# A change to a kernel

A Trainium2 kernel in raw Bass. Each change is traced through the code before it is run; then its result is given, and at the end why.

## The inputs

The reference program's inputs, by name, type and shape:

~~~text
L0_attn_x: float32 [1, 4096, 256]
L0_attn_w_in: float32 [512, 256]
L0_attn_b_in: float32 [512]
L0_attn_A: float32 [256, 64]
L0_attn_Bm: float32 [256, 64]
L0_attn_Cm: float32 [256, 64]
L0_attn_Dv: float32 [256]
L0_attn_w_out: float32 [256, 256]
L0_attn_b_out: float32 [256]
L0_attn_g_norm: float32 [256]
L0_ffn_wg: float32 [256, 8]
L0_ffn_w1: float32 [8, 256, 1024]
L0_ffn_b1: float32 [8, 1024]
L0_ffn_w2: float32 [8, 1024, 256]
L0_ffn_b2: float32 [8, 256]
L1_attn_Wq_down: float32 [256, 1024]
L1_attn_Wk_down: float32 [256, 1024]
L1_attn_Wv_down: float32 [256, 1024]
L1_attn_Wq_up_c: float32 [64, 8]
L1_attn_Wq_up_e: float32 [64, 8]
L1_attn_Wk_up_c: float32 [64, 8]
L1_attn_Wk_up_e: float32 [64, 8]
L1_attn_Wv_up: float32 [64, 16]
L1_attn_Wc: float32 [256, 256]
L1_ffn_input_ids: int32 [2, 128]
L1_ffn_gate_w: float32 [16, 256]
L1_ffn_gate_b: float32 [16]
L1_ffn_w13: float32 [16, 256, 256]
L1_ffn_w2: float32 [16, 256, 128]
L1_ffn_w13_s: float32 [256, 256]
L1_ffn_w2_s: float32 [256, 128]
~~~

## The kernel

This version passes the check below. Parts that the changes do not touch are left out, as marked.

~~~python
from contextlib import ExitStack
import concourse.bass as bass
from concourse import mybir
P = 128
ACT = mybir.ActivationFunctionType
ALU = mybir.AluOpType
AX = mybir.AxisListType
F32 = mybir.dt.float32
BF16 = mybir.dt.bfloat16
U32 = mybir.dt.uint32
F32R = mybir.dt.float32r
T = 4096
D = 256
DH = D // P
TS = 2
TP = T // TS
# ... lines 17 to 21 left out
LEN = TP // CHUNKS
WARM = 20
BL = 12
# ... lines 25 to 29 left out
CAP = K_MOE * ((T + E_MOE - 1) // E_MOE)
# ... lines 31 to 33 left out
HIGH, LOW = 0, 1
# ... lines 35 to 38 left out
    def __init__(self, sem, base=0):
        self.sem, self.base, self.n = sem, base, 0
# ... lines 41 to 44 left out
def project_in(nc, k, a):
    with ExitStack() as ctx:
        sb, sem = k.sbuf(ctx), k.stage_sem
# ... lines 48 to 61 left out
        ab_in, csum, copied, a_copied = (sem(n) for n in ("ab_in", "csum_ready", "csum_copied", "a_copied"))
# ... lines 63 to 65 left out
        block = ctx.enter_context(nc.Block())
# ... lines 67 to 88 left out
        def _(pool):
            pool.memset(k.ident[:, :], 0.0).then_inc(const_ready, 1)
            pool.memset(k.ones[:, :], 1.0).then_inc(const_ready, 1)
            pool.memset(k.eps[:, 0:1], RMS_EPS).then_inc(const_ready, 1)
            pool.memset(k.eps[:, 1:2], LN_EPS).then_inc(const_ready, 1)
            pool.memset(k.zeros[:, :], 0.0).then_inc(k.zeros_ready, 1)
            pool.wait_ge(const_ready, 4)
            pool.affine_select(out=k.ident[:, :], in_=k.ident[:, :], compare_op=ALU.not_equal, fill=1.0,
                               base=0, pattern=[[-1, P]], channel_multiplier=1).then_inc(const_ready, 1)
            pool.wait_ge(const_ready, 5)
            pool.wait_ge(copied, 1)
            for s in range(0, NS, 16):
                pool.tensor_tensor(diag[:, s:s + 16, :], k.ident[:, :].unsqueeze(1).to_broadcast([P, 16, P]),
                                   k.csum[:, 0, s:s + 16].unsqueeze(2).to_broadcast([P, 16, P]), ALU.mult).then_inc(k.diags, 1)
# ... lines 103 to 163 left out
        def _(act):
            act.wait_ge(const_ready, 5)
            for c in range(NC):
                act.wait_ge(meansq, c + 1)
                if c >= 2:
                    act.wait_ge(scaled, DH * (c - 1))
                act.activation(rms[:, c % 2, :], ps[:, c, :], ACT.Sqrt, bias=k.eps[:, 0:1], scale=1.0 / D).then_inc(root, 1)
            for c in range(NC):
                cols = slice(c * CH, (c + 1) * CH)
                for e in range(2 * DH):
                    act.wait_ge(projected, 2 * DH * c + e + 1)
                    if e < DH:
                        act.activation(k.xpT[:, e, WARM + c * CH:WARM + (c + 1) * CH], ps[:, 6 + e, :], ACT.Identity, bias=b[:, e:e + 1]).then_inc(drained, 1)
                    else:
                        n = c * DH + e - DH
                        if n >= 2:
                            act.wait_ge(gated, n - 1)
                        act.activation(sig[:, n % 2, :], ps[:, 4 + n % 2, :], ACT.Sigmoid, bias=b[:, e:e + 1]).then_inc(sigmoid, 1)
def scan_chunks(nc, k, a):
# ... lines 183 to 190 left out
    with ExitStack() as ctx:
        sb, sem = k.sbuf(ctx), k.stage_sem
# ... lines 193 to 204 left out
        block = ctx.enter_context(nc.Block())
# ... lines 206 to 266 left out
        def _(pool):
            def products(B, slot):
                pool.wait_ge(xs_ready, B + 1)
                for t in range(BL):
                    for i in range(NG):
                        n = NG * BL * B + NG * t + i
                        if not isinstance(n, int) or n >= NG * RING_X:
                            pool.wait_ge(u_ready, n - NG * RING_X + 1)
                        halves, states = GROUPS[i]
                        out = part(xb[:, t % RING_X], i).rearrange("p h s c -> p h c s")
                        shape = list(out.shape)
                        x = xs[:, slot, halves, :, t].unsqueeze(3).to_broadcast(shape)
                        b = k.B[:, halves, states].unsqueeze(2).to_broadcast(shape)
                        pool.tensor_tensor(out, x, b, ALU.mult).then_inc(xb_ready, 1)
            for B in range(3):
                products(B, B % 2)
            with pool.Fori(0, (NB - 3) // 2) as i:
                for j in range(2):
                    products(2 * i + 3 + j, (3 + j) % 2)
        @block.scalar
        def _(act):
            def slab(B, slot):
                src = k.xpT[:, :, bass.ds(B * BL, TP)].rearrange("p h (c l) -> p h c l", l=LEN)[:, :, :, 0:BL]
# ... lines 290 to 312 left out
        def _(pe):
            pe.wait_ge(k.diags, 4)
            def outputs(B, j):
                pe.wait_ge(h_ready, NG * BL * (B + 1))
                for s in range(NS):
                    last = pe.matmul(ps[:, 1 + j, 0:BL * DH * CHUNKS], diag[:, s, :],
                                     hist[:, j, :, :, :].rearrange("p t h (s c) -> p (t h) s c", s=NS)[:, :, s, :],
                                     start=(s == 0), stop=(s == NS - 1))
                last.then_inc(y_done, 1)
            for B in range(B0, NLOOP):
                if B >= B0 + 2:
                    pe.wait_ge(y_taken, B - B0 - 1)
                outputs(B, B % 2)
            with pe.Fori(0, (NB - NLOOP) // 2) as i:
                for j in range(2):
                    pe.wait_ge(y_taken, 2 * i + NLOOP + j - B0 - 1)
                    outputs(2 * i + NLOOP + j, (NLOOP + j) % 2)
            pe.wait_ge(counted, 1)
            pe.matmul(ps[:, 7, 0:1], k.ones[:, :], count[:, :], start=True, stop=True).then_inc(summed, 1)
# ... lines 332 to 334 left out
        block = loc.enter_context(nc.Block())
        @block.sync
        def _(sp):
            sp.dma_start(k.xpT[:, :, WARM:WARM + TP], a["x_proj"].rearrange("(h p) t -> p h t", p=P)).then_inc(back, 16)
            sp.wait_ge(back, 16)
def scan_steps(nc, k, a):
    U = 8
    with ExitStack() as ctx:
        sb, sem = k.sbuf(ctx), k.stage_sem
# ... lines 344 to 349 left out
        zeroed, x_slab, ha_ready, u_ready, h_ready, y_ready, y_saved = (sem("seq_" + n) for n in (
            "zeroed", "x_slab", "ha_ready", "u_ready", "h_ready", "y_ready", "y_saved"))
        block = ctx.enter_context(nc.Block())
# ... lines 353 to 385 left out
        def _(act):
            with act.Fori(0, TP // U) as i:
                for t in range(U):
                    act.wait_ge(u_ready, i * U + t + 1)
                    act.activation(h[:, t % 2, :, :], u[:, t % 2, :, :], ACT.Tanh).then_inc(h_ready, 1)
# ... lines 391 to 396 left out
class Norm:
# ... lines 398 to 400 left out
    def stats(self, dve, g):
        k = self.k
        added, aggregated, _, _, _ = k.ln_sems
        for n in range(g * LNG, (g + 1) * LNG):
            dve.bn_stats(k.stats[:, n, :], k.stream[:, n, :]).then_inc(added, 1)
        for n in range(g * LNG, (g + 1) * LNG):
            dve.wait_ge(added, NT * self.turn + n + 1)
# ... lines 408 to 411 left out
        _, aggregated, root, _, _ = k.ln_sems
# ... lines 413 to 415 left out
    def apply(self, dve, g):
        k = self.k
        _, _, root, inv, normed = k.ln_sems
# ... lines 419 to 421 left out
        for n in range(g * LNG, (g + 1) * LNG):
            last = dve.tensor_scalar(k.stream[:, n, :], k.stream[:, n, :], k.moments[:, n, 0:1], k.rstd[:, n:n + 1],
                                     ALU.subtract, ALU.mult)
        last.then_inc(normed, 1)
# ... lines 426 to 432 stand in the diff
        sb, sem = k.sbuf(ctx), k.stage_sem
        w = sb("w_out_sb", [P, DH, D])
# ... lines 435 to 438 left out
        loaded, wg_in, z_ready, projected, added = (sem("po_" + n) for n in ("loaded", "wg_in", "z", "proj", "added"))
        x_in = [sem(f"po_x_in{g}") for g in range(NG_LN)]
        turned, copied, l_done, l_copied, scored = (sem("route_" + n) for n in ("turned", "copied", "l_done", "l_copied", "scored"))
        ps = k.psum
        block = ctx.enter_context(nc.Block())
        @block.sync
        def _(sp):
            for g in range(NG_LN):
                rows = slice(g * LNG // 2, (g + 1) * LNG // 2)
                sp.dma_start(k.stream[:, :, :].rearrange("p (i j) c -> p i (j c)", j=2)[:, rows, :],
                             a["x"].rearrange("(i p j) c -> p i (j c)", p=P, j=2)[:, rows, :]).then_inc(x_in[g], 16)
                if g == 0:
# ... lines 451 to 460 stand in the diff
            for c in range(NC):
                cols = slice(c * CH, (c + 1) * CH)
# ... lines 463 to 465 left out
            for i in range(NPAIR):
# ... lines 467 to 470 left out
                dve.tensor_tensor(pair, pair, ps[:, i % 4, 0:D].unsqueeze(1).to_broadcast([P, 2, D]), ALU.add).then_inc(added, 1)
                g = (i + 1) * 2 // LNG - 1
                if (i + 1) * 2 % LNG == 0:
                    dve.wait_ge(added, i + 1)
# ... lines 475 to 479 left out
        def _(act):
            def copy(g):
                if g >= 2:
                    act.wait_ge(l_done, g - 1)
                for h in range(DH):
                    act.wait_ge(turned, DH * g + h + 1)
                    act.activation(xt[:, g % 2, h, :], ps[:, 4 + h, :], ACT.Copy).then_inc(copied, 1)
            def scores(g):
                act.wait_ge(l_done, g + 1)
                act.activation(logits_T[:, g * CH:(g + 1) * CH], ps[0:E_MOE, 6, :], ACT.Copy).then_inc(l_copied, 1)
            for g in range(NG_LN + 3):
                if g < NG_LN:
                    norm.root(act, g)
                if 2 <= g < NG_LN + 2:
                    copy(g - 2)
                if g >= 3:
                    scores(g - 3)
        @block.tensor
        def _(pe):
# ... lines 499 to 515 left out
            for i in range(NPAIR):
                pe.wait_ge(z_ready, DH * (i * P // CH + 1))
                if i >= 4:
                    pe.wait_ge(added, i - 3)
# ... lines 520 to 537 left out
def make_indices(nc, k):
    with ExitStack() as loc:
        iota_i = k.sbuf(loc)("iota_i", [P, 16], mybir.dt.int32)
        made, tri = k.sem("iota_made"), k.sem("tri_made")
        block = loc.enter_context(nc.Block())
        @block.gpsimd
        def _(pool):
            pool.iota(iota_i[:, :], pattern=[[1, 16]], base=0, channel_multiplier=0).then_inc(made, 1)
            pool.memset(k.before[:, :], 1.0).then_inc(tri, 1)
            pool.wait_ge(tri, 1)
            pool.affine_select(out=k.before[:, :], in_=k.before[:, :], compare_op=ALU.is_ge, fill=0.0,
                               base=-1, pattern=[[1, P]], channel_multiplier=-1).then_inc(tri, 1)
        @block.vector
# ... lines 551 to 557 stand in the diff
        top = sb("route_top", [P, NT, 8])
        top_i = sb("route_top_i", [P, NT, 8], U32)
# ... lines 560 to 567 left out
        row = sb("route_row", [P, K_MOE, NT])
        step, prefixed, gap, put_ready = (sem("route_" + n) for n in ("step", "prefixed", "gap", "put_ready"))
# ... lines 570 to 590 stand in the diff
        def _(dve):
            s = Steps(step)
# ... lines 593 to 614 left out
            dve.tensor_tensor(k.gate[:, 0, :], top[:, :, 1], top[:, :, 0], ALU.subtract).then_inc(gap, 1)
# ... lines 616 to 644 left out
def experts(nc, k, a):
    ST = CAP // P
    HT = HID // P
# ... lines 648 to 651 left out
    with ExitStack() as ctx:
        sb, sem = k.sbuf(ctx), k.stage_sem
# ... lines 654 to 657 left out
        xe = sb("xe_sb", [P, ST, D])
        xeT = sb("xeT_part", [P, 2, DH, CAP], F32R)
        hid = sb("hid_f32", [P, 2, CH])
        hT = sb("hT_part", [P, 2, HT, CAP], F32R)
        ye = sb("ye_sb", [P, ST, D])
# ... lines 663 to 665 left out
        b_in, b1_ready, x_in, w1_in, w2_in, w1_high, w1_low, w2_high, w2_low = (sem("moe_" + n) for n in (
            "biases", "b1_ready", "x_in", "w1_in", "w2_in", "w1_high", "w1_low", "w2_high", "w2_low"))
# ... lines 668 to 673 stand in the diff
                body(e, True)
            body(E_MOE - 1, False)
        @block.sync
        def _(sp):
# ... lines 678 to 681 left out
            def load_x(e):
                sp.dma_start(xe[:, :, :], a["inbox"][bass.ds(e * CAP, CAP), :].rearrange("(s p) d -> p s d", p=P)).then_inc(x_in, 16)
            sp.dma_start(b1[:, :, :], a["b1_T"].rearrange("p (e t) -> p e t", t=HT)).then_inc(b_in, 16)
# ... lines 685 to 690 stand in the diff
                sp.wait_ge(turned, NQ * e + NQ)
                load_x(e + 1)
# ... lines 693 to 697 left out
        def _(pe):
            def transposes(e, q):
# ... lines 700 to 705 left out
                last.then_inc(turned, 1)
            def body(e, more):
# ... lines 708 to 718 left out
                for u in range(NY):
# ... lines 720 to 722 left out
                    for s in (2 * u, 2 * u + 1):
                        for t in range(HT):
                            for n, (hp, wp) in enumerate(SPLIT):
                                last = pe.matmul(ps[:, 6 + u % 2, (s % 2) * D:(s % 2 + 1) * D], hT[:, hp, t, s * P:(s + 1) * P],
                                                 w2[:, wp, t, :], start=(t == 0 and n == 0), stop=(t == HT - 1 and n == 2))
# ... lines 728 to 733 stand in the diff
        @block.scalar
        def _(act):
            act.sem_inc(hid_high, 4)
            def split_w1(e):
                act.wait_ge(w1_in, 16 * e + 16)
                act.activation(w1[:, HIGH, :, :], w1_raw[:, :, :], ACT.Copy).then_inc(w1_high, 1)
            def split_x(e, q):
                h, g = q // (ST // G), q % (ST // G)
                act.wait_ge(turned, NQ * e + q + 1)
                act.activation(xeT[:, HIGH, h, g * CH:(g + 1) * CH], ps[:, q % 2, :], ACT.Copy).then_inc(x_high, 1)
            def body(e, more):
                act.wait_ge(b1_ready, e + 1)
                for m in range(NM):
# ... lines 747 to 749 left out
                    act.activation(hid[:, m % 2, :], ps[:, 2 + m % 4, :], ACT.Relu, bias=b1e[:, t:t + 1]).then_inc(relued, 1)
                    act.activation(hT[:, HIGH, t, c * CH:(c + 1) * CH], ps[:, 2 + m % 4, :], ACT.Relu, bias=b1e[:, t:t + 1]).then_inc(hid_high, 1)
                    if m == 1:
                        act.wait_ge(w2_in, 16 * e + 16)
                        act.activation(w2[:, HIGH, :, :], w2_raw[:, :, :], ACT.Copy).then_inc(w2_high, 1)
                if more:
                    split_w1(e + 1)
# ... lines 757 to 770 stand in the diff
            def split_x(e, q):
                h, g = q // (ST // G), q % (ST // G)
                dve.wait_ge(x_high, NQ * e + q + 1)
                dve.tensor_tensor(xeT[:, LOW, h, g * CH:(g + 1) * CH], ps[:, q % 2, :],
                                  xeT[:, HIGH, h, g * CH:(g + 1) * CH].bitcast(F32), ALU.subtract).then_inc(x_low, 1)
            def body(e, more):
                for m in range(NM):
# ... lines 778 to 780 left out
                    dve.tensor_tensor(hT[:, LOW, t, c * CH:(c + 1) * CH], hid[:, m % 2, :],
                                      hT[:, HIGH, t, c * CH:(c + 1) * CH].bitcast(F32), ALU.subtract).then_inc(hid_low, 1)
# ... lines 783 to 796 left out
        def _(pool):
# ... lines 798 to 804 left out
            def split_w1(e):
                pool.wait_ge(w1_high, e + 1)
                pool.tensor_tensor(w1[:, LOW, :, :], w1_raw[:, :, :], w1[:, HIGH, :, :].bitcast(F32), ALU.subtract).then_inc(w1_low, 1)
            def body(e, more):
                pool.wait_ge(w2_high, e + 1)
                pool.tensor_tensor(w2[:, LOW, :, :], w2_raw[:, :, :], w2[:, HIGH, :, :].bitcast(F32), ALU.subtract).then_inc(w2_low, 1)
# ... lines 811 to 813 left out
                pool.dma_start(a["outbox"][bass.ds(e * CAP, CAP), :].rearrange("(s p) d -> p s d", p=P), ye[:, :, :]).then_inc(y_out, 16)
# ... lines 815 to 818 left out
NH = 16
HD = D // NH
HE = HD // 2
LAT = 64
NCH = T // CH
QT = CH // P
NSPLIT = 3
# ... lines 826 to 844 stand in the diff
            for w, (c, e) in enumerate(((a["wq_up_c"], a["wq_up_e"]), (a["wk_up_c"], a["wk_up_e"]))):
# ... lines 846 to 865 stand in the diff
                               k.psum[:, w, c * D:(c + 1) * D].rearrange("p (h r d) -> p r h d", h=NH, r=2), ACT.Copy)
        act.activation(full[:, 2, :, :], k.psum[:, 2, :].rearrange("p (c n) -> p c n", c=DH), ACT.Copy).then_inc(copied, 1)
        act.wait_ge(copied, 1)
        act.activation(wfold[:, HIGH, :, :, :], full[:, :, :, :], ACT.Copy).then_inc(high, 1)
        for w in range(2):
            for c in range(DH):
                src = full[:, w, c, P:].rearrange("p (i j) -> p i j", j=2)
                dst = rot[:, w, c, :].rearrange("p (i j) -> p i j", j=2)
                act.activation(dst[:, :, 0], src[:, :, 1], ACT.Copy, scale=-1.0)
                last = act.activation(dst[:, :, 1], src[:, :, 0], ACT.Copy)
# ... lines 876 to 886 stand in the diff
        sp.wait_ge(low, 2)
        sp.dma_start(a["rot_parts"], wrot[:, :, :, :, :].rearrange("p s w h d -> p (s w h d)").bitcast(F32)).then_inc(k.fold_saved, 16)
        sp.wait_ge(k.fold_saved, 32)
    return {"load": load, "zeros": zeros, "tensor": tensor, "scalar": scalar, "lows": lows, "store": store}
def combine_and_project(nc, k, a):
# ... lines 892 to 898 stand in the diff
        sb, sem = k.sbuf(ctx), k.stage_sem
        xT = sb("x2_T", [P, 2, DH, XR * CH], F32R)
# ... lines 901 to 905 left out
        parts = sb("qk_split", [P, 2, 2, 2, CH], F32R)
        fetched = [sem(f"fetched{r}") for r in range(R)]
        first, added, turned, x_high, x_low = (sem("combine_" + n) for n in ("first", "added", "turned", "high", "low"))
# ... lines 909 to 911 left out
        projected, high, low = ([sem(f"qkv_{n}{r}") for r in (PLAIN, ROT)] for n in ("projected", "high", "low"))
        v_ones = sem("qkv_v_ones")
        stored = [[sem(f"qkv_stored{r}{b}") for b in (0, 1)] for r in (PLAIN, ROT)]
        ps = k.psum
        def columns(part, i):
            at = i % (2 * XR) * 2 * P
# ... lines 918 to 920 left out
        def bank(m, r, rot=0):
            return m % 2 if r == PLAIN else 2 + 2 * (m % 2) + rot
# ... lines 923 to 926 left out
        block = ctx.enter_context(nc.Block())
        @block.sync
        def _(sp):
            def store(m):
                c, w = m // 2, m % 2
                for r in (PLAIN, ROT):
                    sp.wait_ge(low[r], m + 1)
# ... lines 934 to 940 stand in the diff
                if c >= 2:
                    sp.wait_ge(t2_ready, 2 * (c - 1))
                for dst, src in ((cos, a["cos_T"]), (sin, a["sin_T"])):
                    sp.dma_start(dst[:, c % 2, :], src[:, c * CH:(c + 1) * CH]).then_inc(t_in[c % 2], 16)
                if c >= 1:
                    store(2 * c - 2)
                    store(2 * c - 1)
            store(NU - 2)
            store(NU - 1)
            for r in (PLAIN, ROT):
# ... lines 951 to 953 left out
        def _(pool):
            def gather(n):
                if n >= R:
                    pool.wait_ge(added, n - R + 1)
# ... lines 958 to 961 left out
            def low_rot(m):
                pool.wait_ge(high[ROT], m + 1)
                pool.tensor_tensor(parts[:, ROT, m % 2, LOW, :], rest[:, m % 2, :], parts[:, ROT, m % 2, HIGH, :].bitcast(F32),
                                   ALU.subtract).then_inc(low[ROT], 1)
# ... lines 966 to 968 left out
            pool.memset(k.v[:, :, :, HD:HD + 1], 1.0).then_inc(v_ones, 1)
# ... lines 970 to 978 left out
        def _(pe):
# ... lines 980 to 985 left out
            def turn(i):
# ... lines 987 to 989 left out
                for h in range(DH):
                    for j in range(2):
                        at = (h * 2 + j) * P
                        last = pe.transpose(ps[:, 7, at:at + P], k.stream[:, 2 * i + j, h * P:(h + 1) * P], k.ident[:, :])
                last.then_inc(turned, 1)
            def plain(m):
                c, w = m // 2, m % 2
                pe.wait_ge(x_low, 2 * c + 2)
                if m >= 2:
                    pe.wait_ge(low[PLAIN], m - 1)
                project(ps[:, bank(m, PLAIN), :], k.wfold, 0, w, slice(c % XR * CH, (c % XR + 1) * CH)).then_inc(projected[PLAIN], 1)
            def rotated(m):
# ... lines 1002 to 1006 left out
                project(ps[:, bank(m, ROT, 1), :], k.wrot, 0, w, cols).then_inc(projected[ROT], 1)
            def values(m):
                if m >= 1:
                    pe.wait_ge(v_copied, m)
                for n in (2 * m, 2 * m + 1):
                    at = n % (XR * QT) * P
                    for i, (wp, xp) in enumerate(SPLIT):
                        for h in range(DH):
                            last = pe.matmul(v_bank(n), xT[:, xp, h, at:at + P], k.wfold[:, wp, 2, h, :],
                                             start=(i == 0 and h == 0), stop=(i == 2 and h == DH - 1))
                last.then_inc(v_done, 1)
            for j in range(TURN, NU + QKV):
                i, m = j - TURN, j - QKV
                if m == 0:
                    pe.wait_ge(fold_in, 32)
# ... lines 1022 to 1031 stand in the diff
                act.wait_ge(turned, i + 1)
                if i >= 2 * XR:
                    act.wait_ge(v_done, 2 * (i // 2 - XR + 1))
                for h in range(DH):
                    last = act.activation(columns(HIGH, i)[:, h], turn_bank(h), ACT.Copy)
                last.then_inc(x_high, 1)
            def high_part(m, r):
                act.wait_ge(projected[PLAIN] if r == PLAIN else rotated, m + 1)
                if m >= 2:
                    act.wait_ge(stored[r][m % 2], 32 * (m // 2))
                value = ps[:, bank(m, PLAIN), :] if r == PLAIN else rest[:, m % 2, :]
                act.activation(parts[:, r, m % 2, HIGH, :], value, ACT.Copy).then_inc(high[r], 1)
            def v_copy(m):
                act.wait_ge(v_done, m + 1)
                act.activation(k.v[:, 2 * m:2 * m + 2, :, 0:HD], ps[:, 6, :].rearrange("p (n e d) -> p n e d", n=2, d=HD), ACT.Copy).then_inc(v_copied, 1)
# ... lines 1047 to 1051 left out
            for j in range(NU + QKV):
                i, m, g = j - TURN, j - QKV, j // 2 - 1
                if j % 2 == 0 and 0 <= g < NG_LN:
# ... lines 1055 to 1068 stand in the diff
            def add(n, c):
                if c == 0:
# ... lines 1071 to 1073 left out
                dve.scalar_tensor_tensor(k.stream[:, n, :], got[:, n % R, c, :], k.gate[:, c, n:n + 1], k.stream[:, n, :],
                                         ALU.mult, ALU.add).then_inc(added if c else first, 1)
            def turn(i):
                dve.wait_ge(x_high, i + 1)
                for h in range(DH):
                    last = dve.tensor_tensor(columns(LOW, i)[:, h], turn_bank(h), columns(HIGH, i)[:, h].bitcast(F32), ALU.subtract)
                last.then_inc(x_low, 1)
            def low_part(m):
                dve.wait_ge(high[PLAIN], m + 1)
                dve.tensor_tensor(parts[:, PLAIN, m % 2, LOW, :], ps[:, bank(m, PLAIN), :], parts[:, PLAIN, m % 2, HIGH, :].bitcast(F32),
                                  ALU.subtract).then_inc(low[PLAIN], 1)
            def rope(m):
# ... lines 1086 to 1089 left out
                if m >= 2:
                    dve.wait_ge(low[ROT], m - 1)
# ... lines 1092 to 1131 left out
SROWS = 3 * HD
MROWS = 2
# ... lines 1134 to 1147 left out
def attention_plan():
# ... lines 1149 to 1157 left out
    av_end, o_copied, folded, landed = {}, 0, {}, {}
# ... lines 1159 to 1193 left out
        can = []
# ... lines 1195 to 1223 left out
        start, _, kind, x = min((c for c in can if c[0] <= soonest + SOON), key=lambda c: c[1])
# ... lines 1225 to 1258 left out
def attention(nc, k, a):
    units, rows = attention_units()
    plan_pe, plan_act, plan_dve, _ = attention_plan()
# ... lines 1262 to 1278 left out
    with ExitStack() as ctx:
        sb, sem = k.sbuf(ctx), k.stage_sem
# ... lines 1281 to 1303 left out
        block = ctx.enter_context(nc.Block())
        def load_first(eng, dst, w, parts, c):
            cols = slice(2 * CH * c, 2 * CH * (c + 1))
            for j in range(2):
                for r, part in enumerate(parts):
                    at = 64 * j + r * HD
# ... lines 1310 to 1312 left out
        def _(sp):
            def load(p):
# ... lines 1315 to 1317 left out
                for j in range(2):
                    e = 2 * p + j
                    for dst, w, parts in ((q, 0, (HIGH, LOW, HIGH)), (kk, 1, (HIGH, HIGH, LOW))):
                        for r, part in enumerate(parts):
                            at = 64 * j + r * HD
                            sp.dma_start(dst[at:at + HD, b, :].bitcast(F32),
                                         a["qk_rows"][w, part, e].rearrange("r x t -> (r x) t")).then_inc(qk_in[b], 16)
            def maxima(n):
# ... lines 1326 to 1331 left out
                for j in range(2):
                    at = 64 * j + SROWS
# ... lines 1334 to 1337 left out
            for b in range(2):
                for j in range(2):
                    at = 64 * j + SROWS
# ... lines 1341 to 1349 left out
        def _(pool):
# ... lines 1351 to 1363 left out
            def normalize(n):
                p, (qa, qb) = n // 4, SEGMENTS[n]
                at = 32 * (p % 4)
# ... lines 1367 to 1396 left out
        def _(pe):
            pe.wait_ge(consts, 18)
            pe.wait_ge(cleared, 2)
            def scores(s):
# ... lines 1401 to 1412 left out
                for j in heads:
                    at = slice(64 * j, 64 * j + SROWS)
                    last = pe.matmul(ps[:, bank_of_S(s, j), 0:width], q[at, b, i * P:(i + 1) * P], kk[at, b, mm * CH:mm * CH + width],
                                     start=True, stop=not diag)
                if diag:
                    for h in range(2):
                        for j in heads:
                            at = slice(64 * j, 64 * j + 64)
                            last = pe.matmul(ps[:, bank_of_S(s, j), width - P:width], iden[h][at, :], mask[h][at, :], start=False, stop=(h == 1))
                last.then_inc(s_done, 1)
            def scores_T(t):
# ... lines 1424 to 1436 left out
                at = slice(64 * j, 64 * j + SROWS + MROWS)
                last = pe.matmul(ps[:, bank, o:CH], kk[at, b, kt * P:(kt + 1) * P],
                                 q[at, b, qc * CH + o:(qc + 1) * CH], start=True, stop=not diag)
                if diag:
                    at = slice(64 * j, 64 * j + 64)
# ... lines 1442 to 1444 left out
            def values(g):
                pe.wait_ge(taken, slots["ST", 2 * GROUP * (g + 1) - 1] + 1)
                for u in range(GROUP * g, GROUP * (g + 1)):
                    n, qc, kt = units[u]
                    c = chunk_of[n, SEGMENTS[n].index(qc)]
                    if kt == 0 and c:
                        pe.wait_ge(o_copied, c)
                    for j in range(2):
                        for half in range(2):
                            lo = max(0, max(0, kt - QT * qc) * P - HALF * half)
                            if lo < HALF:
                                at = 32 * (2 * j + half)
                                last = pe.matmul(ps[at:at + HD + 1, 7, lo:HALF], k.v[:, kt, 2 * (n // 4) + j, :],
                                                 pt[:, u % RING_P, j, HALF * half + lo:HALF * (half + 1)],
                                                 start=(kt == 0), stop=(kt == QT * qc + 1 + 2 * half))
                last.then_inc(av_done, 1)
# ... lines 1461 to 1502 left out
        def _(dve):
# ... lines 1504 to 1511 left out
            def finish(n):
                now = m[:, n % 2, :, :]
                high, low = (nm[:, n % 2, 0:32].rearrange("p (j s x) -> p j s x", j=2, s=2)[:, :, part, :] for part in (HIGH, LOW))
# ... lines 1515 to 1538 left out
def project_attention(nc, k, a, xT):
    norm = Norm(k)
    PAIRS_LN = LNG // 2
    with ExitStack() as ctx:
        sb, sem = k.sbuf(ctx), k.stage_sem
        wc = sb("wc_sb", [P, DH, D])
        loaded, projected, added = (sem("pa_" + n) for n in ("loaded", "projected", "added"))
        x_turned, high, low = (sem("x3_" + n) for n in ("turned", "high", "low"))
        ps = k.psum
        block = ctx.enter_context(nc.Block())
        @block.sync
        def _(sp):
            sp.dma_start(wc[:, :, :], a["wc"].rearrange("(h p) e -> p h e", p=P)).then_inc(loaded, 16)
        @block.tensor
        def _(pe):
            def turn(g):
                norm.wait(pe, g)
                for i in range(g * PAIRS_LN, (g + 1) * PAIRS_LN):
                    if i >= 2:
                        pe.wait_ge(low, i - 1)
                    for h in range(DH):
                        for j in range(2):
                            at = (h * 2 + j) * P
# ... lines 1562 to 1576 left out
        def _(act):
            def turn(g):
                for i in range(g * PAIRS_LN, (g + 1) * PAIRS_LN):
                    act.wait_ge(x_turned, i + 1)
                    act.activation(xT[:, HIGH, :, i * 2 * P:(i + 1) * 2 * P],
                                   ps[:, 2 + i % 2, :].rearrange("c (h t) -> c h t", h=DH), ACT.Copy).then_inc(high, 1)
            for n in range(NT):
                if n % LNG == 2 and n // LNG >= 1:
                    norm.root(act, n // LNG - 1)
                if n % LNG == 3 and n // LNG >= 2:
                    turn(n // LNG - 2)
            norm.root(act, NG_LN - 1)
            turn(NG_LN - 2)
            turn(NG_LN - 1)
# ... lines 1591 to 1615 left out
INTER = 128
# ... lines 1617 to 1619 left out
        sb, sem = k.sbuf(ctx), k.stage_sem
# ... lines 1621 to 1635 left out
        block = ctx.enter_context(nc.Block())
        @block.sync
        def _(sp):
            sp.dma_start(wg[:, :, :], a["gate_w_T"].rearrange("(h p) e -> p h e", p=P)).then_inc(loaded, 16)
            sp.dma_start(gb[:, :], a["gate_b"].partition_broadcast(P)).then_inc(loaded, 16)
        @block.tensor
        def _(pe):
            pe.wait_ge(w_split, 2)
            for c in range(NCH):
                if c >= 4:
                    pe.wait_ge(l_copied, c - 3)
                for n, (wp, xp) in enumerate(SPLIT):
                    for h in range(DH):
                        last = pe.matmul(ps[0:NE, c % 4, :], wg_part[:, wp, h, :], xT[:, xp, h, c * CH:(c + 1) * CH],
                                         start=(n == 0 and h == 0), stop=(n == 2 and h == DH - 1))
                last.then_inc(l_chunk, 1)
            for n in range(NT):
                pe.wait_ge(l_copied, n // QT + 1)
                last = pe.transpose(ps[:, 4, n * NE:(n + 1) * NE], logits_T[:, n * P:(n + 1) * P], k.ident[0:NE, 0:NE])
            last.then_inc(logits, 1)
        @block.scalar
        def _(act):
            act.wait_ge(loaded, 32)
            act.activation(wg_part[:, HIGH, :, :], wg[:, :, :], ACT.Copy).then_inc(w_split, 1)
            for c in range(NCH):
                act.wait_ge(l_chunk, c + 1)
                act.activation(logits_T[:, c * CH:(c + 1) * CH], ps[0:NE, c % 4, :], ACT.Copy).then_inc(l_copied, 1)
            act.wait_ge(logits, 1)
            act.activation(scores[:, :, :], ps[:, 4, :].rearrange("p (n e) -> p n e", e=NE), ACT.Sigmoid).then_inc(scored, 1)
# ... lines 1665 to 1691 left out
def swiglu_experts(nc, k, a, xT, out):
# ... lines 1693 to 1695 left out
    with ExitStack() as ctx:
        sb, sem = k.sbuf(ctx), k.stage_sem
# ... lines 1698 to 1701 left out
        hid = sb("hidden_f32", [P, 2, CH])
        hT = sb("hidden_T", [P, 2, 2, CH], F32R)
        w_in, w_high, w_low, stored = (sem("sw_" + n) for n in ("w_in", "w_high", "w_low", "stored"))
        up_done, sig_done, t_done, full, high, low, down_done, added = (sem("sw_" + n) for n in (
            "up", "sig", "t", "full", "high", "low", "down", "added"))
        ps = k.psum
        block = ctx.enter_context(nc.Block())
# ... lines 1709 to 1721 left out
        def _(sp):
            def load(e):
                sp.wait_ge(w_low, e + 1)
                sp.dma_start(w_raw[:, 0:WCOLS].rearrange("p (h f) -> p h f", h=DH),
                             a["w13_T"][bass.ds(e * D, D), :].rearrange("(h p) f -> p h f", p=P)).then_inc(w_in, 16)
                sp.dma_start(w_raw[:, WCOLS:], a["w2_T"][bass.ds(e * INTER, INTER), :]).then_inc(w_in, 16)
            with sp.Fori(0, NEX) as e:
                load(e)
            for c in range(NCH):
                norm.wait(sp, c)
                tiles = slice(c * QT // 2, (c + 1) * QT // 2)
                sp.dma_start(out.rearrange("(i p j) c -> p i (j c)", p=P, j=2)[:, tiles, :],
                             k.stream[:, :, :].rearrange("p (i j) c -> p i (j c)", j=2)[:, tiles, :]).then_inc(stored, 16)
            sp.wait_ge(stored, 16 * NCH)
        @block.tensor
        def _(pe):
            pe.sem_inc(down_done, 2)
            def up(e, b, c):
# ... lines 1740 to 1743 left out
                for half in range(2):
                    for n, (wp, xp) in enumerate(SPLIT):
                        for h in range(DH):
                            at = h * 2 * INTER + half * INTER
# ... lines 1748 to 1794 left out
        def _(pool):
            def weights(e, b):
                pool.wait_ge(w_high, e + 1)
                pool.tensor_tensor(w_part[:, b, LOW, :], w_raw[:, :], w_part[:, b, HIGH, :].bitcast(F32), ALU.subtract).then_inc(w_low, 1)
            pool.sem_inc(w_low, 1)
            weights(0, 0)
            with pool.Fori(0, NE // 2) as i:
                weights(2 * i + 1, 1)
                weights(2 * i + 2, 0)
# ... lines 1804 to 1841 left out
def build_program(nc, a, out):
    with ExitStack() as ctx:
# ... lines 1844 to 1849 left out
        k.sem = lambda name: nc.alloc_semaphore(name=name)
        k.sbuf = lambda c: (lambda name, shape, dt=F32: c.enter_context(nc.sbuf_tensor(name, shape, dt)))
        sb = k.sbuf(ctx)
        k.psum = ctx.enter_context(nc.psum_tensor("psum", [P, 8, CH], F32))
# ... lines 1854 to 1856 left out
        k.zeros = sb("zeros", [P, D])
# ... lines 1858 to 1867 left out
        k.before = sb("before", [P, P])
        k.gate = sb("gate", [P, K_MOE, NT])
        k.take = sb("take", [P, K_MOE, NT], U32)
# ... lines 1871 to 1876 stand in the diff
        build_attention(nc, k, a, out)
def build_attention(nc, k, a, out):
    with ExitStack() as ctx:
        sb = k.sbuf(ctx)
        a["qk_rows"] = nc.dram_tensor("qk_rows", [2, 2, NH, 2, HE, T], F32).ap()
        a["max_parts"] = nc.dram_tensor("max_parts", [4, 32, P], F32).ap()
        a["o_raw"] = nc.dram_tensor("o_raw", [NSEG, 2, P, HALF], F32).ap()
        a["o_inv"] = nc.dram_tensor("o_inv", [NSEG, 2 * QT * HALF], F32).ap()
        k.v = sb("v_all", [P, NT, NH, HD + 1])
        with ExitStack() as inner:
            si = k.sbuf(inner)
            k.wfold = si("w_fold", [P, 2, 3, DH, D], F32R)
            k.wrot = si("w_rot", [P, 2, 2, DH, P], F32R)
# ... lines 1890 to 1898 left out
def build_scan(nc, k, a):
    with ExitStack() as scan:
        ss = k.sbuf(scan)
# ... lines 1902 to 1908 left out
        with nc.If(seams > 0):
            nc.all_engine_barrier()
            reload_x(nc, k, a)
            nc.all_engine_barrier()
# ... lines 1913 to 1925 stand in the diff
    import numpy as np
    n = {k: np.asarray(v) for k, v in inputs.items()}
    c = np.ascontiguousarray
    x = n["L0_attn_x"][0]
    return {
# ... lines 1931 to 1935 left out
        "wq_down_T": c(n["L1_attn_Wq_down"].T), "wk_down_T": c(n["L1_attn_Wk_down"].T), "wv_down_T": c(n["L1_attn_Wv_down"].T),
# ... lines 1937 to 1963 left out
~~~

## The check

Each version is built for the chip and then run in the instruction-level simulator with its race detector on. The run must end, and the outputs must be finite and agree with the reference within bounds. A version can fail by a data race, a semaphore race, a deadlock, NaN or inf, wrong values, a read of memory that it has not written, or a refusal by the build. The simulator fills memory that was never written with NaN and refuses most reads of bytes that still belong to an earlier tile.

## Change 1, to the kernel above

~~~diff
--- before.py
+++ after.py
@@ -426,7 +426,7 @@
     def wait(self, eng, g):
         eng.wait_ge(self.k.ln_sems[4], NT // LNG * self.turn + g + 1)
 NG_LN = NT // LNG
-def project_out(nc, k, a, fold):
+def project_out(nc, k, a):
     norm = Norm(k)
     assert CH == LNG * P
     with ExitStack() as ctx:
@@ -451,10 +451,6 @@
                     sp.dma_start(w[:, :, :], a["w_out_T"].rearrange("(h p) e -> p h e", p=P)).then_inc(loaded, 16)
             sp.dma_start(bo[:, :], a["b_out"].rearrange("(o e) -> o e", o=1)).then_inc(loaded, 16)
             sp.dma_start(wg[:, :, :], a["wg"].rearrange("(h p) e -> p h e", p=P)).then_inc(wg_in, 16)
-            fold["load"](sp)
-        @block.gpsimd
-        def _(pool):
-            fold["zeros"](pool)
         @block.vector
         def _(dve):
             NC = TP // CH
@@ -551,7 +547,7 @@
         def _(dve):
             dve.wait_ge(made, 1)
             dve.tensor_copy(k.iota[:, :], iota_i[:, :]).then_inc(made, 1)
-def route_tokens(nc, k, a, fold):
+def route_tokens(nc, k, a):
     with ExitStack() as ctx:
         sb, sem = k.sbuf(ctx), k.stage_sem
         logits = sb("route_logits", [P, NT, E_MOE])
@@ -570,21 +566,13 @@
         es = sem("route_exp")
         ps = k.psum
         block = ctx.enter_context(nc.Block())
-        @block.sync
-        def _(sp):
-            fold["store"](sp)
-        @block.gpsimd
-        def _(pool):
-            fold["lows"](pool)
         @block.tensor
         def _(pe):
-            fold["tensor"](pe)
             pe.wait_ge(step, 4)
             pe.matmul(ps[:, 6, 0:2 * P], k.before[:, :], pairs[:, :, :, :], start=True, stop=True)
             pe.matmul(ps[:, 5, 0:2 * P], k.ones[:, :], pairs[:, :, :, :], start=True, stop=True).then_inc(prefixed, 1)
         @block.scalar
         def _(act):
-            fold["scalar"](act)
             act.wait_ge(gap, 1)
             act.activation(k.gate[:, 1, :], k.gate[:, 0, :], ACT.Exp).then_inc(es, 1)
         @block.vector
@@ -668,6 +656,8 @@
         turned, x_high, x_low, hidden, relued, hid_high, hid_low, summed, saved, y_out, y_free = (sem("moe_" + n) for n in (
             "turned", "x_high", "x_low", "hidden", "relued", "hid_high", "hid_low", "summed", "saved", "y_out", "y_free"))
         ps = k.psum
+        fold = fold_weights(k, a, xe[:, :, :].rearrange("p s d -> p (s d)"), ye[:, :, :].rearrange("p s d -> p (s d)"),
+                            hid[:, 0, :], hT[:, :, :, :].rearrange("p s t c -> p (s t c)"))
         block = ctx.enter_context(nc.Block())
         def all_experts(eng, body):
             with eng.Fori(0, E_MOE - 1) as e:
@@ -685,6 +675,8 @@
             sp.dma_start(b2[:, :, :].rearrange("p e d -> p (e d)"), a["b2"].rearrange("e d -> (e d)").partition_broadcast(P)).then_inc(b_in, 16)
             load_w1(0)
             load_w2(0)
+            fold["load"](sp)
+            fold["store"](sp)
             sp.wait_ge(k.scattered, 16 * K_MOE * NT)
             load_x(0)
             with sp.Fori(0, E_MOE - 1) as e:
@@ -728,6 +720,7 @@
                     last.then_inc(summed, 1)
                     if more:
                         transposes(e + 1, u)
+            fold["tensor"](pe)
             for q in range(NQ):
                 transposes(0, q)
             all_experts(pe, body)
@@ -757,14 +750,18 @@
                     for q in range(NQ):
                         split_x(e + 1, q)
             split_w1(0)
+            fold["scalar"](act)
             for q in range(NQ):
                 split_x(0, q)
+            act.wait_ge(k.fold_saved, 32)
             all_experts(act, body)
         @block.vector
         def _(dve):
             dve.sem_inc(x_low, 2)
             dve.sem_inc(hid_low, 2)
             dve.sem_inc(saved, 2)
+            fold["zeros"](dve)
+            fold["lows"](dve)
             dve.wait_ge(b_in, 32)
             def biases(e):
                 dve.tensor_copy(b1e[:, :], b1[:, bass.ds(e, 1), :].rearrange("p o t -> p (o t)")).then_inc(b1_ready, 1)
@@ -826,19 +823,18 @@
 PAIRS = [(0, 0), (0, 1), (0, 2), (1, 0), (1, 1), (2, 0)]
 KROWS = len(PAIRS) * HD
 MASKED = -1e30
-def fold_weights(k, a, ctx):
-    sb, sem = k.sbuf(ctx), k.sem
-    down = sb("down_sb", [P, 3, NH // 2, D])
-    up = sb("up_sb", [P, 3, 2, HD])
-    full = sb("fold_f32", [P, 3, DH, D])
-    rot = sb("rot_f32", [P, 2, DH, P])
-    wfold = sb("fold_part", [P, 2, 3, DH, D], F32R)
-    wrot = sb("rot_part", [P, 2, 2, DH, P], F32R)
+def fold_weights(k, a, even, odd, small, parts):
+    sem = k.sem
+    down = [tile.rearrange("p (m c) -> p m c", c=D) for tile in (even, odd, even)]
+    up = small[:, 0:6 * HD].rearrange("p (w g d) -> p w g d", w=3, g=2)
+    full = odd[:, 0:3 * DH * D].rearrange("p (w c d) -> p w c d", w=3, c=DH)
+    rot = odd[:, 3 * DH * D:].rearrange("p (w c d) -> p w c d", w=2, c=DH)
+    wfold = parts[:, 0:6 * DH * D].rearrange("p (s w c d) -> p s w c d", s=2, w=3, c=DH)
+    wrot = parts[:, 6 * DH * D:6 * DH * D + 4 * DH * P].rearrange("p (s w c d) -> p s w c d", s=2, w=2, c=DH)
     zeroed, down_in, up_in, folded, copied, turned, high, low = (sem("fold_" + n) for n in (
         "zeroed", "down_in", "up_in", "folded", "copied", "turned", "high", "low"))
     def load(sp):
-        for w, src in enumerate((a["wq_down_T"], a["wk_down_T"], a["wv_down_T"])):
-            sp.dma_start(down[:, w, :, :], src.rearrange("(m p) c -> p m c", p=P)).then_inc(down_in, 16)
+        sp.dma_start(down[0], a["wq_down_T"].rearrange("(m p) c -> p m c", p=P)).then_inc(down_in, 16)
         sp.wait_ge(zeroed, 1)
         for g in range(2):
             rows = slice(g * LAT, (g + 1) * LAT)
@@ -846,20 +842,23 @@
                 sp.dma_start(up[rows, w, g, 0:HE], c).then_inc(up_in, 16)
                 sp.dma_start(up[rows, w, g, HE:HD], e).then_inc(up_in, 16)
             sp.dma_start(up[rows, 2, g, :], a["wv_up"]).then_inc(up_in, 16)
-    def zeros(pool):
-        pool.memset(up[:, :, :, :], 0.0).then_inc(zeroed, 1)
+        sp.dma_start(down[1], a["wk_down_T"].rearrange("(m p) c -> p m c", p=P)).then_inc(down_in, 16)
+        sp.wait_ge(folded, 1)
+        sp.dma_start(down[2], a["wv_down_T"].rearrange("(m p) c -> p m c", p=P)).then_inc(down_in, 16)
+    def zeros(dve):
+        dve.memset(up[:, :, :, :], 0.0).then_inc(zeroed, 1)
     def tensor(pe):
-        pe.wait_ge(down_in, 48)
         pe.wait_ge(up_in, 160)
         for w in range(3):
+            pe.wait_ge(down_in, 16 * w + 16)
             for m in range(NH // 2):
                 for c in range(DH):
                     at = c * D + m * 2 * HD
-                    last = pe.matmul(k.psum[:, w, at:at + 2 * HD], down[:, w, m, c * P:(c + 1) * P],
+                    last = pe.matmul(k.psum[:, w, at:at + 2 * HD], down[w][:, m, c * P:(c + 1) * P],
                                      up[:, w, :, :].rearrange("p g d -> p (g d)"), start=True, stop=True)
-        last.then_inc(folded, 1)
+            last.then_inc(folded, 1)
     def scalar(act):
-        act.wait_ge(folded, 1)
+        act.wait_ge(folded, 3)
         for w in range(2):
             for c in range(DH):
                 act.activation(full[:, w, c, :].rearrange("p (r h d) -> p r h d", r=2, h=NH),
@@ -876,11 +875,11 @@
         last.then_inc(turned, 1)
         act.wait_ge(turned, 1)
         act.activation(wrot[:, HIGH, :, :, :], rot[:, :, :, :], ACT.Copy).then_inc(high, 1)
-    def lows(pool):
-        pool.wait_ge(high, 1)
-        pool.tensor_tensor(wfold[:, LOW, :, :, :], full[:, :, :, :], wfold[:, HIGH, :, :, :].bitcast(F32), ALU.subtract).then_inc(low, 1)
-        pool.wait_ge(high, 2)
-        pool.tensor_tensor(wrot[:, LOW, :, :, :], rot[:, :, :, :], wrot[:, HIGH, :, :, :].bitcast(F32), ALU.subtract).then_inc(low, 1)
+    def lows(dve):
+        dve.wait_ge(high, 1)
+        dve.tensor_tensor(wfold[:, LOW, :, :, :], full[:, :, :, :], wfold[:, HIGH, :, :, :].bitcast(F32), ALU.subtract).then_inc(low, 1)
+        dve.wait_ge(high, 2)
+        dve.tensor_tensor(wrot[:, LOW, :, :, :], rot[:, :, :, :], wrot[:, HIGH, :, :, :].bitcast(F32), ALU.subtract).then_inc(low, 1)
     def store(sp):
         sp.wait_ge(low, 1)
         sp.dma_start(a["fold_parts"], wfold[:, :, :, :, :].rearrange("p s w h d -> p (s w h d)").bitcast(F32)).then_inc(k.fold_saved, 16)
@@ -892,7 +891,7 @@
     R = 12
     XR = 3
     NU = NCH * 2
-    TURN, QKV = 2, 5
+    TURN, QKV = 3, 5
     PLAIN, ROT = 0, 1
     norm = Norm(k)
     with ExitStack() as ctx:
@@ -934,7 +933,7 @@
                     for s in (HIGH, LOW):
                         sp.dma_start(a["qk_rows"][w, s, :, r, :, c * CH:(c + 1) * CH],
                                      parts[:, r, m % 2, s, :].bitcast(F32)).then_inc(stored[r][m % 2], 16)
-            sp.wait_ge(k.fold_saved, 32)
+            sp.wait_ge(added, 4)
             sp.dma_start(k.wfold[:, :, :, :, :].rearrange("p s w h d -> p (s w h d)").bitcast(F32), a["fold_parts"]).then_inc(fold_in, 16)
             sp.dma_start(k.wrot[:, :, :, :, :].rearrange("p s w h d -> p (s w h d)").bitcast(F32), a["rot_parts"]).then_inc(fold_in, 16)
             for c in range(NCH):
@@ -1022,10 +1021,10 @@
                 if m >= 0:
                     plain(m)
                     rotated(m)
+                if m >= 0:
+                    values(m)
                 if i < NPAIR:
                     turn(i)
-                if m >= 0:
-                    values(m)
         @block.scalar
         def _(act):
             def turn(i):
@@ -1055,14 +1054,14 @@
                     norm.root(act, g)
                 if m >= 1:
                     high_part(m - 1, ROT)
+                if m >= 0:
+                    high_part(m, PLAIN)
                 if j % 2 == 0 and 0 <= g < NG_LN:
                     apply(g)
                 if m >= 0:
-                    high_part(m, PLAIN)
+                    v_copy(m)
                 if 0 <= i < NPAIR:
                     turn(i)
-                if m >= 0:
-                    v_copy(m)
             high_part(NU - 1, ROT)
         @block.vector
         def _(dve):
@@ -1871,6 +1870,8 @@
         k.put = sb("put", [P, K_MOE, NT], U32)
         k.take_ready, k.scattered = k.sem("take_ready"), k.sem("scattered")
         k.fold_saved = k.sem("fold_saved")
+        a["fold_parts"] = nc.dram_tensor("fold_parts", [P, 2 * 3 * DH * D], F32).ap()
+        a["rot_parts"] = nc.dram_tensor("rot_parts", [P, 2 * 2 * DH * P], F32).ap()
         build_scan(nc, k, a)
         experts(nc, k, a)
         free_semaphores(nc, k)
@@ -1913,13 +1914,9 @@
             scan_steps(nc, k, a)
             nc.all_engine_barrier()
         nc.all_engine_barrier()
-        with ExitStack() as routing:
-            a["fold_parts"] = nc.dram_tensor("fold_parts", [P, 2 * 3 * DH * D], F32).ap()
-            a["rot_parts"] = nc.dram_tensor("rot_parts", [P, 2 * 2 * DH * P], F32).ap()
-            fold = fold_weights(k, a, routing)
-            project_out(nc, k, a, fold)
-            make_indices(nc, k)
-            route_tokens(nc, k, a, fold)
+        project_out(nc, k, a)
+        make_indices(nc, k)
+        route_tokens(nc, k, a)
         free_semaphores(nc, k)
 SCRATCH = {"x_proj": ([D, TP], F32), "max_rows": ([BUFS, NSPLIT * NT, P], BF16), "qk_parts": ([2, NSPLIT, D, T], BF16), "inbox": ([8 * 1024, D], F32), "outbox": ([8 * 1024, D], F32)}
 def host_layout(inputs):
~~~

### Trace

1. The hunks, in order.
- `project_out` and `route_tokens` lose the `fold` argument with its load, zeros, store, lows, tensor and scalar calls.
- `experts` builds `fold` over `xe`, `ye`, `hid[:, 0, :]` and `hT`. SP runs load and store before `load_x(0)`; PE runs tensor before the first transposes. ACT runs scalar after `split_w1(0)` and later waits for `k.fold_saved` 32; DVE runs zeros and lows.
- `fold_weights` turns its tiles into views. `down` becomes three loads, of which 0 and 2 share `xe` and 1 uses `ye`. PE waits `16 * w + 16` on `down_in` per projection, and `folded` now counts to 3.
- `combine_and_project`: `TURN` goes from 2 to 3, SP waits for `added` 4 instead of `fold_saved`, and `values`/`turn`, `apply`/`high_part` and `v_copy`/`turn` are reordered.
- The DRAM tensors `fold_parts` and `rot_parts` are created in `build_program`; `build_scan` drops the routing stack.

2. Shapes of the views. The `inbox` of 8 * 1024 rows and `CAP` fit eight experts with CAP 1024, so ST = 8, and `xe` and `ye` have 8 * 256 = 2048 columns. `down` needs NH // 2 * D = 2048, an exact fit. `up` takes 96 of the 512 columns of `hid`. `full` takes 1536 columns of `ye` and `rot` the last 2 * 2 * 128 = 512. `wfold` takes 3072 and `wrot` 1024, together 4096 F32R columns of `hT`, whose size is 2 * HT * 1024; HT of at least 2 suffices. HID is left out, but the views are small beside an MoE hidden layer. The dtypes match: `hT` is F32R, as the old `wfold` was, and the rest are F32.

3. Is `up` written before PE reads it? DVE executes `dve.memset(up...)` with `zeroed`, and SP waits for `zeroed` 1 before the small loads. Per g there are two `w` trips of two loads plus one, so five; ten in all give 160. PE waits `up_in` 160, the full total. No subset of the ten can make that count.

4. What does each wait on `down_in` prove? The SP order is: `dma_start(down[0])` with +16; wait `zeroed`; ten small loads; `dma_start(down[1])` with +16; wait `folded` 1; `dma_start(down[2])` with +16. Nothing between the first two down loads waits on `down_in`. `sp.wait_ge(zeroed, 1)` depends only on a DVE memset, and the small loads go to another semaphore that SP does not wait for. Hence `down[0]` and `down[1]` can be in flight together on one semaphore.

5. On PE the first trip is `pe.wait_ge(down_in, 16)` with w = 0, then matmuls that read `down[0]`, which is `xe`. The old line was `pe.wait_ge(down_in, 48)`, met only by all three. Can another set of increments meet 16? Each load is [128, 8, 256] and spreads over up to 16 DMA engines, each posting its own +1. The Trainium skill's DMA page says that completion is not FIFO per issuing engine, and that two DMAs in flight sharing one semaphore can satisfy a wait before the earlier has landed. For example, leaving `up_in` aside, 10 from `down[0]` and 6 from `down[1]` make 16 while part of `xe` is unwritten.

6. Does `up_in` 160 close this? It proves that the ten small loads landed, and those were issued after `down[0]`. A later DMA's full count says nothing about an earlier DMA's other engines, by the same page. The semaphore write is strongly ordered on its own engine only; the small loads have LAT = 64 rows and the full k is not shown to cover the engines in a way that orders `down_in`. Unless each engine's work is ordered by it, the wait at 16 still has two possible incrementers. The suspicion stays.

7. Second trip: `wait_ge(down_in, 32)` needs `down[0]` and `down[1]`. `down[2]` is issued after `folded` 1, which PE raises when the w = 0 matmuls finish. PE may then already sit at the 32 wait with `down[1]` unfinished, so `down[2]` is in flight beside it. The value 32 is again reachable by a mixture. Third trip: 48 is the total and proves everything.

8. Do other users of a counted DMA semaphore in this kernel wait at partial totals with several in flight? `x_in[g]` is one semaphore per group; `stored[r][m % 2]` and `t_in[c % 2]` are split by parity; `fold_in` and `b_in` are waited at 32. These do not excuse the new partial waits.

9. Is `xe` reused too early? `down[2]` overwrites it after `folded` 1, after the last w = 0 matmul, and TensorE matmuls complete in program order. `load_x(0)` follows `store`, whose `low` waits lead back through `high` to `folded` 3. `ye`: ACT writes `full` only after `folded` 3, so PE has finished with `down[1]`. Both close.

10. `hT` and `hid`: ACT waits `fold_saved` 32 before `all_experts`, so both stores have read `hT`. DVE's LOW writes follow ACT's HIGH ones. `hid` is rewritten after `folded` 3. PSUM banks 0 to 2 are read by ACT before `high`, and `load_x(0)` comes after `low` 2. The wait of `transposes` on `x_in` is left out, but its input `xe` cannot be ready before that load.

11. Deadlock in `experts`: DVE's zeros come first, then `lows` waits on ACT, ACT on `folded` 3, PE on SP's loads, and SP on `zeroed` and `folded` 1. `split_w1(0)` needs only `w1_in`, loaded earlier by SP. The chain has no cycle.

12. `combine_and_project`: pair i is now turned at j = i + 3 and unit m runs at j = m + 5. `plain(0)` needs `x_low` 2, meaning pairs 0 and 1, turned at j = 3 and 4, so it proceeds at j = 5. At m = 8, pairs 8 and 9 were turned at j = 11 and 12, before 13. The last, m = 15, needs 16 pairs, with pair 15 turned at j = 18 and m = 15 at j = 20. ACT's turn(6) needs `v_done` 2, from values(1) at j = 6, long before j = 9. `values(m)` waits `v_copied` m from ACT's previous trip. DVE's loop is left out, so its order is unverified. `added` 4 is reached by early DVE work, and `fold_saved` was already awaited by SP in `experts`.

13. Ranking: the partial waits on `down_in` at 16 and 32 are the likely earliest fault. The one at 32 can be met by increments of different in-flight DMAs, and so can the one at 16 unless `up_in` 160 covers `down[0]`. The matmul may also read unfinished bytes, but the semaphore itself is the ambiguous object, so a semaphore race is forecast before a data race. The remaining doubt is whether the detector treats one queue's DMAs as ordered.

Verdict before the run: it fails with a semaphore race (chance of passing: 17 in 100).

### Result

The version failed with a semaphore race.

~~~text
SemaphoreRace: SP (I-4528) increments semaphore 133:fold_down_in from 32 to 48 and is not ordered after PE (I-4588)'s wait for it >= 32, which can be met by SP (I-4526) (incremented it to 32) and also by this update: on hardware the wait may pass after either.
~~~

## Trying a fix

Step 7 found it: SP's I-4528 is `down[2]`, I-4526 is `down[1]`, and PE's I-4588 waits for 32. `folded` 1 orders `down[2]` after neither that wait nor `down[1]`'s landing. Steps 4 and 5 suspect the same slip at 16; the wait at 32 needs ordering or a full total.

~~~diff
--- before.py
+++ after.py
@@ -835,5 +835,5 @@
         "zeroed", "down_in", "up_in", "folded", "copied", "turned", "high", "low"))
     def load(sp):
-        sp.dma_start(down[0], a["wq_down_T"].rearrange("(m p) c -> p m c", p=P)).then_inc(down_in, 16)
+        sp.dma_start(down[0], a["wq_down_T"].rearrange("(m p) c -> p m c", p=P)).then_inc(up_in, 16)
         sp.wait_ge(zeroed, 1)
         for g in range(2):
@@ -845,11 +845,13 @@
         sp.dma_start(down[1], a["wk_down_T"].rearrange("(m p) c -> p m c", p=P)).then_inc(down_in, 16)
         sp.wait_ge(folded, 1)
+        sp.wait_ge(down_in, 16)
         sp.dma_start(down[2], a["wv_down_T"].rearrange("(m p) c -> p m c", p=P)).then_inc(down_in, 16)
     def zeros(dve):
         dve.memset(up[:, :, :, :], 0.0).then_inc(zeroed, 1)
     def tensor(pe):
-        pe.wait_ge(up_in, 160)
+        pe.wait_ge(up_in, 176)
         for w in range(3):
-            pe.wait_ge(down_in, 16 * w + 16)
+            if w:
+                pe.wait_ge(down_in, 16 * w)
             for m in range(NH // 2):
                 for c in range(DH):
~~~

`down[0]` joins the ten small loads, so `up_in` 176 is the total of eleven. `down_in` now carries only `down[1]` and `down[2]`; SP sees 16 before issuing the latter, which orders its increment after those that PE's wait counts. The last wait, 32, is a total. No semaphore or memory is added, and `down[1]` waits on nothing from PE, so no cycle arises. The remaining risk is a hidden fault in the left-out lines of `experts` or the reordered `combine_and_project`. Chance of passing: 77 in 100.

The patched version passed the check.

The run confirms that both fold waits are accepted; the version was not run on a chip. The patch cures the fault: `up_in` 176 is a full total, and SP's wait puts the `down[2]` increment after all of `down[1]`'s. It gives up letting those two loads overlap. The message named only the wait at 32, so the move of `down[0]` to `up_in`, which no run tested alone, is not proven necessary.

## Why change 1 failed

An increment that a wait for at least a count did not count is safe when it is ordered after the wait, or after the increments that the wait counted; here `down[2]`'s was ordered after neither. By the Trainium skill's DMA page up to 16 engines post their +1 independently. Before the change `pe.wait_ge(down_in, 48)` took all three loads, so no increment was left uncounted. In the failing version, 10 increments from `down[1]` and 6 from `down[2]` could make up the second 16: PE would read `ye` partly unwritten, so a chip can compute wrong values (not run).

The trace in hindsight. The forecast was right. Step 7 decided it; steps 4 to 6 suspected the same fault at 16, which the message does not name. The patched version has neither. Step 6 stretches the DMA page: the page says it of a later load on one engine, and by its rule a 64-row load uses 16, each posting its +1 after that engine's earlier writes, so the fault at 16 is less sure than the one at 32. The result settles the doubt in step 13 for this wait: the detector did not accept the order of SP's two loads as deciding which one meets it. Step 2's size of `hT`, step 10 on `transposes`, and step 12's DVE order and `added` 4 rested on left-out lines.

To carry over. When one wait for the total of several DMA loads is split into partial waits, check whether a later load on the same semaphore can be in flight before each wait is met; if so, give each group of loads that is waited for together its own semaphore, or have the issuing engine wait for the earlier loads' full count first.
